# A change to a kernel

A Trainium2 kernel in raw Bass. Each change is traced through the code before it is run; then its result is given, and at the end why.

## The inputs

From the reference program:

~~~python
kernel_name = 'mk_sandwich_d1_jaxref_r8_98fb61'
~~~

The reference program's inputs, by name, type and shape:

~~~text
L0_attn_x: float32 [1, 2048, 128]
L0_attn_W_hg: float32 [256, 128]
L0_attn_W_out: float32 [128, 128]
L0_ffn_wqkv: float32 [2, 128, 1536]
L0_ffn_q_scale: float32 [2, 64]
L0_ffn_k_scale: float32 [2, 64]
L0_ffn_wo: float32 [2, 512, 128]
L0_ffn_ln_g: float32 [2, 128]
L0_ffn_ln_b: float32 [2, 128]
L0_ffn_w1: float32 [2, 128, 682]
L0_ffn_b1: float32 [2, 682]
L0_ffn_w2: float32 [2, 341, 128]
L0_ffn_b2: float32 [2, 128]
~~~

## The kernel

This version passes the check below. Parts that the changes do not touch are left out, as marked.

~~~python
from contextlib import ExitStack
import numpy as np
import concourse.bass as bass
from concourse import mybir
F32 = mybir.dt.float32
F32R = mybir.dt.float32r
BF16 = mybir.dt.bfloat16
I32 = mybir.dt.int32
ALU = mybir.AluOpType
ACT = mybir.ActivationFunctionType
AX = mybir.AxisListType
P = 128
DIM = 128
N = 2048
HEADS, DH, WINDOW = 8, 64, 64
INNER = HEADS * DH
PAIRS = HEADS // 2
HID = int(DIM * 4 * 2 / 3)
DEPTH = 2
TILES = N // P
GT = 4
GROUPS = TILES // GT
GTOK = GT * P
LAST = DEPTH * GROUPS
CHUNKS = [(0, 128), (128, 128), (256, HID - 256)]
TAIL = HID - 256
TABW = 4 * DH
MASKED = -1.0e30
# ... lines 29 to 35 stand in the diff
    t = np.arange(N, dtype=np.float32)
    freqs = (t[:, None] * inv[None, :]).astype(np.float32).astype(np.float64)
    base = ((half + np.float32(0.4 * DH)) / np.float32(1.4 * DH)).astype(np.float32).astype(np.float64)
    power = (t.astype(np.float64) - N // 2) / float(WINDOW // 2)
    scale = base[None, :] ** power[:, None]
    cos, sin = np.cos(freqs), np.sin(freqs)
    both = lambda a, b: np.concatenate([a, b], axis=1)
    q, k = 8.0 * scale, 1.0 / scale
    return np.concatenate([both(cos * q, cos * q), both(sin * q, -sin * q),
                           both(cos * k, cos * k), both(sin * k, -sin * k)], axis=1).astype(np.float32)
def constant_block():
    r, c = np.arange(P)[:, None], np.arange(P)[None, :]
    a = r % WINDOW
    band = (c >= a) & (c <= a + WINDOW)
    first = band & ((r >= WINDOW) | (c >= WINDOW))
    m = lambda ok: np.where(ok, 0.0, MASKED)
    return np.concatenate([np.eye(P), m(band), m(first)], axis=1).astype(np.float32)
def sandwich_kernel(nc, x, w_hg_t, w_out_t, wqkv, wo, ln_g, ln_b, w1, b1, w2, b2,
                    tables, head_scales, consts, out):
    ctx = ExitStack()
    with ctx:
        def sb(name, shape, dt=F32):
            return ctx.enter_context(nc.sbuf_tensor(name, shape, dt))
        def sem(name):
            return ctx.enter_context(nc.semaphore(name))
        group_in = nc.dram_tensor("group_in", (LAST, 1 + GTOK, DIM), F32, kind="Internal").ap()
# ... lines 62 to 75 left out
        wqkv_raw = [sb(f"wqkv_raw{l}", [P, 3 * INNER]) for l in range(DEPTH)]
        wqkv_hi = [sb(f"wqkv_hi{l}", [P, 3 * INNER], F32R) for l in range(DEPTH)]
        w1_raw = [sb(f"w1_raw{l}", [P, 2 * HID]) for l in range(DEPTH)]
        w1_hi = [sb(f"w1_hi{l}", [P, 2 * HID], F32R) for l in range(DEPTH)]
        wqkv_lo = [sb(f"wqkv_lo{l}", [P, 3 * INNER], F32R) for l in range(DEPTH)]
        w1_lo = [sb(f"w1_lo{l}", [P, 2 * HID], F32R) for l in range(DEPTH)]
        wo_sb = [sb(f"wo_sb{l}", [P, 4, DIM]) for l in range(DEPTH)]
        w2_sb = [sb(f"w2_sb{l}", [P, 3, DIM]) for l in range(DEPTH)]
        lngb = [sb(f"lngb{l}", [P, 2]) for l in range(DEPTH)]
        b1_sb = [sb(f"b1_sb{l}", [P, 6]) for l in range(DEPTH)]
        head_scale = sb("head_scale", [P, TABW])
        x_in = sb("x_in", [P, TILES, DIM])
        normed = sb("normed", [P, TILES, DIM])
        act_t_hi = sb("act_t_hi", [P, GTOK], F32R)
        act_t_lo = sb("act_t_lo", [P, GTOK], F32R)
        coef_a = sb("coef_a", [P, GTOK])
        sig_gate = sb("sig_gate", [P, GTOK])
        sig_hidden = sb("sig_hidden", [P, GTOK])
        value_b = sb("value_b", [P, GTOK])
        scan_h = sb("scan_h", [P, GTOK])
        scan_carry = sb("scan_carry", [P, 1])
        h_tok = sb("h_tok", [P, GT, DIM])
        x_res = sb("x_res", [P, GT, DIM])
        tab_raw = sb("tab_raw", [P, GT, TABW])
        tab = sb("tab", [P, GT, TABW])
# ... lines 101 to 107 stand in the diff
        q_even = sb("q_even", [P, PAIRS, P])
        q_odd = sb("q_odd", [P, PAIRS, P])
        k_t = sb("k_t", [P, PAIRS, WINDOW + GTOK])
        v_tok = [sb(f"v_tok{i}", [P, INNER]) for i in range(GT)]
        v_mid = [sb(f"v_mid{i}", [P, INNER]) for i in range(GT)]
        neg_max = [sb(f"neg_max{i}", [P, HEADS]) for i in range(2)]
        row_sum = [sb(f"row_sum{i}", [P, HEADS]) for i in range(2)]
        inv_sum = sb("inv_sum", [P, HEADS])
        probs = sb("probs", [P, HEADS, P])
        probs_t = sb("probs_t", [P, HEADS, P])
        o_tok = sb("o_tok", [P, INNER])
        o_t = sb("o_t", [P, 4, P])
        x_attn = sb("x_attn", [P, GT + 1, DIM])
        x_early = sb("x_early", [P, 2, DIM])
        h2 = sb("h2", [P, GT, DIM])
        h2_t = sb("h2_t", [P, GTOK])
# ... lines 124 to 127 left out
        y_out = sb("y_out", [P, GT, DIM])
        stats = sb("stats", [P, TILES + GT, 6])
        mean_var = sb("mean_var", [P, TILES + GT, 2])
        shift = sb("shift", [P, TILES])
# ... lines 132 to 144 left out
        init_done = sem("init_done")
        consts_in, w_mix_in, w_ffn_in = sem("consts_in"), sem("w_mix_in"), sem("w_ffn_in")
        x_in_done = [sem(f"x_in_done{g}") for g in range(GROUPS)]
        w_big_in, hidden_read, x1_ready = sem("w_big_in"), sem("hidden_read"), sem("x1_ready")
        const_bf, w_mix_split, w_split = sem("const_bf"), sem("w_mix_split"), sem("w_split")
        zero_row, zeros_ready = sem("zero_row"), sem("zeros_ready")
        w_mix_high, w_high = sem("w_mix_high"), sem("w_high")
        xn_ready, xnt_done, xnt_hi, xnt_lo = sem("xn_ready"), sem("xnt_done"), sem("xnt_hi"), sem("xnt_lo")
        hg_done, sig_done, scan_done = sem("hg_done"), sem("sig_done"), sem("scan_done")
        mixed, mix_done, k_carried = sem("mixed"), sem("mix_done"), sem("k_carried")
        mix_act, shift_ready = sem("mix_act"), sem("shift_ready")
        early_moved = sem("early_moved")
        xf_ready, xf_stored = sem("xf_ready"), sem("xf_stored")
        h_in, tab_in = sem("h_in"), sem("tab_in")
        h_first_in, x_res_first = sem("h_first_in"), sem("x_res_first")
        res_in = [sem(f"res_in{i}") for i in range(GT)]
        v_mid_in = [sem(f"v_mid_in{i}") for i in range(GT)]
        tab_ready = sem("tab_ready")
        ht_done, ht_hi, ht_lo = sem("ht_done"), sem("ht_hi"), sem("ht_lo")
# ... lines 164 to 169 stand in the diff
        pv_done, o_ready, ot_done, ot_saved = sem("pv_done"), sem("o_ready"), sem("ot_done"), sem("ot_saved")
        wo_done, xa_ready = sem("wo_done"), sem("xa_ready")
        h2_in, carry_in, h2_ready = sem("h2_in"), sem("carry_in"), sem("h2_ready")
        h2t_done, h2t_saved, h2_split = sem("h2t_done"), sem("h2t_saved"), sem("h2_split")
        up_done, gelu_done, gated_done = sem("up_done"), sem("gelu_done"), sem("gated_done")
        down_done, y_read, y_ready = sem("down_done"), sem("y_read"), sem("y_ready")
        out_ready, stored = sem("out_ready"), sem("stored")
        FIRST_LAYER = 32 * GROUPS
        y_normed = sem("y_normed")
        dve_chain = sem("dve_chain")
        settled = {e.name: sem(f"settled_{e.name}") for e in (mybir.EngineType.SP, mybir.EngineType.DVE, mybir.EngineType.Pool)}
        block = ctx.enter_context(nc.Block())
        def need(eng, s, value):
            if isinstance(value, int) and value <= 0:
                return
            eng.wait_ge(s, value)
            if eng.engine == mybir.EngineType.SP and not isinstance(value, int):
                settle(eng)
        def settle(eng):
            eng.sem_inc(settled[eng.engine.name], 1)
        class At:
            def __init__(self, G, j, back, layer):
# ... lines 192 to 194 left out
                if isinstance(self.t, int):
                    self.valid = 0 <= self.t < DEPTH * TILES
                    self.layer = self.t // TILES
                    self.first = self.t % TILES == 0
                else:
                    self.valid, self.layer, self.first = True, layer, False
        def passes(eng, body, steps=None):
            body(-1, 0)
            body(0, 0)
            for layer in range(DEPTH):
                G0, G1 = GROUPS * layer + 1, GROUPS * (layer + 1) - 1
                if steps:
                    steps.enter()
                with eng.Fori(G0, G1) as G:
                    if steps:
                        steps.at(G - G0, CHAIN[layer])
                    body(G, layer)
                if steps:
                    steps.leave(G1 - G0)
                body(G1, layer)
                body(G1 + 1, layer)
        class Steps:
            def __init__(self, eng, s):
                self.eng, self.sem, self.base, self.n = eng, s, 0, 0
            def mark(self, ins):
                ins.then_inc(self.sem, 1)
                self.n += 1
            def catch_up(self):
                self.eng.wait_ge(self.sem, self.base + self.n)
            def link(self, ins):
                self.mark(ins)
                self.catch_up()
# ... lines 227 to 230 left out
            def leave(self, times):
                assert self.n == self.each, f"a pass of the loop has {self.n} steps"
                self.base, self.n = self.start + times * self.each, 0
        @block.sync
        def _(sp):
# ... lines 236 to 240 left out
            for l in range(DEPTH):
# ... lines 242 to 245 left out
            for l in range(DEPTH):
# ... lines 247 to 252 left out
                for part in range(2):
                    for c, (c0, cn) in enumerate(CHUNKS):
                        src = b1[l][part * HID + c0:part * HID + c0 + cn].rearrange("(p a) -> p a", a=1)
                        sp.dma_start(b1_sb[l][0:cn, 3 * part + c:3 * part + c + 1], src).then_inc(w_ffn_in, 16)
# ... lines 257 to 274 left out
            def load_h2(F):
                need(sp, xa_ready, GT * F + GT)
                need(sp, early_moved, F + 1)
                sp.dma_start(h2[0:1, :, 64:128], x_attn[P - 1:P, 0:GT, 64:128]).then_inc(h2_in, 16)
                sp.dma_start(h2[:, :, 0:64], x_attn[:, 1:GT + 1, 0:64]).then_inc(h2_in, 16)
                sp.dma_start(h2[1:113, :, 64:128], x_attn[0:112, 1:GT + 1, 64:128]).then_inc(h2_in, 16)
                sp.dma_start(h2[113:128, :, 64:128], x_attn[112:127, 1:GT + 1, 64:128]).then_inc(h2_in, 16)
# ... lines 282 to 286 left out
            def store(F, layer):
                if layer == 0:
# ... lines 289 to 292 left out
                else:
                    need(sp, out_ready, F - GROUPS + 1)
                    sp.dma_start(by_group(out)[F - GROUPS], y_out[:, :, :]).then_inc(stored, 16)
                need(sp, carry_in, 16 * (F + 1))
            def store_mixed(g):
                sp.dma_start(tiles_of(group_in[g, 1:1 + GTOK, :]), group_tiles(normed, g)).then_inc(xf_stored, 16)
                if not (isinstance(g, int) and g == GROUPS - 1):
                    src = normed[P - 1:P, GT * g + GT - 1, :]
                    sp.dma_start(group_in[g + 1, 0:1, :], src).then_inc(xf_stored, 16)
# ... lines 302 to 314 left out
            def body(G, layer):
                number = isinstance(G, int)
                for j in range(GT):
                    cur = At(G, j, 0, layer)
                    if j == 0 and not (number and not 0 <= G < LAST - 1):
                        load_tables(G + 1)
                        if layer == 0 or (number and G <= GROUPS):
# ... lines 322 to 325 left out
                    ffn = j == 0 and not (number and G < 1)
                    if ffn:
                        load_h2(G - 1)
                    if cur.valid and not (number and cur.t < GT):
                        load_residual(cur.group, cur.slot)
                    if cur.valid:
                        need(sp, pv_done, cur.t - 3)
                        need(sp, v_saved, cur.t + 1)
                        sp.dma_start(v_mid[cur.slot][0:64, :], v_tok[(cur.slot - 1) % GT][64:128, :]).then_inc(v_mid_in[cur.slot], 16)
                        sp.dma_start(v_mid[cur.slot][64:128, :], v_tok[cur.slot][0:64, :]).then_inc(v_mid_in[cur.slot], 16)
                    if ffn:
                        load_carry(G - 1)
                        if number and G == LAST:
                            store(LAST - 2, DEPTH - 1)
                if not (number and (G < 1 or G == LAST - 1)):
                    store(G - 1, (G - 1) // GROUPS if number else layer)
            passes(sp, body)
            sp.wait_ge(stored, FIRST_LAYER + 16 * GROUPS)
        @block.gpsimd
        def _(pool):
            pool.memset(zeros[:, :], 0.0).then_inc(zeros_ready, 1)
            pool.memset(q_even[:, :, :], 0.0).then_inc(init_done, 1)
            pool.memset(q_odd[:, :, :], 0.0).then_inc(init_done, 1)
            pool.memset(k_t[:, :, 0:WINDOW], 0.0).then_inc(k_carried, 1)
# ... lines 350 to 355 stand in the diff
                pool.wait_ge(w_high, 2 * l + 2)
                pool.tensor_tensor(wqkv_lo[l][:, :], wqkv_raw[l][:, :], wqkv_hi[l][:, :].bitcast(F32), ALU.subtract).then_inc(w_split, 1)
                pool.tensor_tensor(w1_lo[l][:, :], w1_raw[l][:, :], w1_hi[l][:, :].bitcast(F32), ALU.subtract).then_inc(w_split, 1)
            def add_mixed(g):
                if 0 < g < GROUPS - 1:
                    pool.wait_ge(mix_act, g)
                else:
                    pool.wait_ge(mix_done, 1 if g == 0 else 2)
                pool.tensor_tensor(group_tiles(x_in, g), group_tiles(x_in, g), group_tiles(normed, g), ALU.add).then_inc(x1_ready, 1)
            low_parts(0)
            for g in range(GROUPS):
                add_mixed(g)
            def scale_table(G, j):
                pool.wait_ge(tab_in, 32 * (G + 1))
                pool.tensor_tensor(tab[:, j, :], tab_raw[:, j, :], head_scale[:, :], ALU.mult).then_inc(tab_ready, 1)
# ... lines 371 to 376 stand in the diff
                    cur = At(G, j, 0, layer)
                    t = cur.t
                    if cur.valid:
                        pool.wait_ge(q_rot, 2 * (t + 1))
                        pool.wait_ge(k_rot, 2 * (t + 1))
                        need(pool, kt_done, t)
                        pool.tensor_tensor(rot[:, :, 0:32], rot_cos[:, :, 0:32], rot_sin[:, :, 32:64], ALU.add).then_inc(rot_added, 1)
# ... lines 384 to 389 stand in the diff
                        pool.tensor_tensor(rot[:, :, :], rot[:, :, :],
                                           rn[:, 0:2 * HEADS].unsqueeze(2).broadcast_to([P, 2 * HEADS, DH]),
                                           ALU.mult).then_inc(rot_scaled, 1)
                    if cur.valid and cur.slot == 0 and not (number and G < 0):
                        pool.wait_ge(k_saved, t)
                        pool.wait_ge(s_done, 2 * (t - GT + 1))
                        settle(pool)
                        if cur.first:
                            pool.memset(k_t[:, :, 0:WINDOW], 0.0).then_inc(k_carried, 1)
                        else:
                            pool.tensor_copy(k_t[:, :, 0:WINDOW], k_t[:, :, GTOK:GTOK + WINDOW]).then_inc(k_carried, 1)
                    if j == 3 and (G > GROUPS if number else layer == DEPTH - 1):
                        g = G - 1 - GROUPS
                        pool.wait_ge(y_normed, g + 1)
                        pool.tensor_tensor(y_out[:, :, :], y_out[:, :, :], group_tiles(x_in, g), ALU.add).then_inc(out_ready, 1)
            passes(pool, body)
        W_IN = 16 * DEPTH * 12
        @block.tensor
        def _(pe):
# ... lines 409 to 419 left out
            def mixer_project(g):
# ... lines 421 to 423 left out
                for n, b in enumerate((q_bank, k_bank)):
                    cols = slice(n * P, (n + 1) * P)
                    product3(b[:, :], w_hg_hi[:, cols], act_t_hi[:, :], w_hg_lo[:, cols], act_t_lo[:, :],
# ... lines 427 to 454 left out
            def transpose_qk(a):
                pe.wait_ge(rot_scaled, a.t + 1)
                for half, (b, ready) in enumerate(((qt_bank, qt_done), (kt_bank, kt_done))):
                    for p in range(PAIRS):
                        h = half * HEADS + 2 * p
                        last = pe.transpose(b[:, p * P:(p + 1) * P], rot[:, h:h + 2, :].rearrange("p h d -> p (h d)"), ident)
                    last.then_inc(ready, 1)
# ... lines 462 to 467 left out
            def project_qkv(a):
# ... lines 469 to 473 left out
                tok = slice(a.slot * P, (a.slot + 1) * P)
                for n, (b, ready) in enumerate(((q_bank, q_done), (k_bank, k_done), (v_bank, v_done))):
                    w = slice(n * INNER, (n + 1) * INNER)
# ... lines 477 to 479 left out
                    product3(b[:, :], act_t_hi[:, tok], wqkv_hi[a.layer][:, w],
                             act_t_lo[:, tok], wqkv_lo[a.layer][:, w]).then_inc(ready, 1)
# ... lines 482 to 486 left out
            def project_out(a):
                pe.wait_ge(ot_saved, a.t + 1)
                for c in range(4):
                    last = pe.matmul(misc_bank[:, 0:DIM], o_t[:, c, :], wo_sb[a.layer][:, c, :],
# ... lines 491 to 505 left out
            def mix_values(a):
# ... lines 507 to 510 left out
                pe.wait_ge(v_saved, min(a.t + 3, DEPTH * TILES) if isinstance(a.t, int) else a.t + 3)
                for h in range(HEADS):
                    cols = slice(h * DH, (h + 1) * DH)
                    for low, v in ((0, v_mid[a.slot]), (64, v_tok[a.slot])):
                        last = pe.matmul(o_bank[low:low + 64, cols], probs_t[:, h, low:low + 64], v[:, cols],
                                         start=True, stop=True)
                last.then_inc(pv_done, 1)
            def transpose_h2(F):
                pe.wait_ge(h2_ready, F + 1)
                for k in range(GT):
                    last = pe.transpose(h2t_bank[:, k * P:(k + 1) * P], h2[:, k, :], ident)
                last.then_inc(h2t_done, 1)
            def feed_forward(F, layer, t_now):
                taken = min(t_now, DEPTH * TILES) if isinstance(F, int) else t_now
                pe.wait_ge(h2t_saved, 2 * F + 1)
                for c, (c0, cn) in enumerate(CHUNKS):
                    if c == 1:
                        pe.wait_ge(q_rot, 2 * taken)
                        pe.wait_ge(k_rot, 2 * taken)
                        pe.wait_ge(squared, 2 * taken)
                    if c == 2:
                        pe.wait_ge(ot_saved, min(t_now - 3, DEPTH * TILES) if isinstance(F, int) else t_now - 3)
                        pe.wait_ge(xa_ready, min(t_now - 4, DEPTH * TILES) if isinstance(F, int) else t_now - 4)
                        pe.wait_ge(o_ready, min(t_now - 2, DEPTH * TILES) if isinstance(F, int) else t_now - 2)
                    for part, b in enumerate(up_bank[c]):
                        w = slice(part * HID + c0, part * HID + c0 + cn)
                        last = product3(b[0:cn, :], w1_hi[layer][:, w], h2_hi[:, :], w1_lo[layer][:, w], h2_lo[:, :],
                                        (h2_split, F + 1) if c == 0 and part == 0 else None)
                    last.then_inc(up_done, 1)
                for c, (c0, cn) in enumerate(CHUNKS):
                    pe.wait_ge(gated_done, 3 * F + c + 1)
                    for k in range(GT):
                        rows = cn + 1 if c == 2 else cn
                        last = pe.matmul(y_bank[:, k * P:(k + 1) * P], gated[0:rows, c, k * P:(k + 1) * P],
# ... lines 545 to 551 stand in the diff
            pe.wait_ge(w_split, 2)
            transpose_inputs(0)
            def body(G, layer):
                number = isinstance(G, int)
                if number and G == GROUPS - 1:
                    pe.wait_ge(w_high, 2 * DEPTH)
                    pe.wait_ge(w_split, 2 * DEPTH)
                for j in range(GT):
                    cur, prev, mid, done, after = (At(G, j, back, layer) for back in range(5))
                    ffn = j == 2 and not (number and G < 1)
                    if cur.valid:
                        project_qkv(cur)
                    if after.valid:
                        project_out(after)
                    if mid.valid:
                        transpose_probs(mid, 0)
                        transpose_probs(mid, 1)
                    if prev.valid:
                        if j == 3:
                            pe.wait_ge(y_read, G + 1)
                        transpose_qk(prev)
                    if done.valid:
                        transpose_o(done)
                    if mid.valid:
                        mix_values(mid)
                    if prev.valid:
                        pe.wait_ge(q_saved, 2 * (prev.t + 1))
                        pe.wait_ge(k_saved, prev.t + 1)
                    if j == 0 and not (number and not 0 <= G < LAST - 1):
# ... lines 581 to 583 left out
                    if prev.valid:
                        scores(prev, 0)
                        scores(prev, 1)
                    if ffn:
                        feed_forward(G - 1, (G - 1) // GROUPS if number else layer, cur.t + 1 if not number
                                     else min(cur.t + 1, DEPTH * TILES + 4))
            passes(pe, body)
        @block.scalar
        def _(act):
# ... lines 593 to 609 left out
            act.wait_ge(w_big_in, 32 * DEPTH)
            for l in range(DEPTH):
# ... lines 612 to 614 left out
            for n, m in enumerate(mask_bf):
                src = const[:, (n + 1) * P:(n + 2) * P]
                act.copy(m[:, :].rearrange("p (h k) -> p h k", h=GT),
                         src.unsqueeze(1).broadcast_to([P, GT, P])).then_inc(const_bf, 1)
            act.wait_ge(w_ffn_in, W_IN)
            def group_normalise(g, src):
                for k in range(GT):
                    t = GT * g + k
                    last = act.activation(normed[:, t, :], src(k), ACT.Identity, bias=shift[:, t:t + 1], scale=rn[:, t:t + 1])
# ... lines 624 to 639 left out
                    need(act, o_ready, a.t - 1)
                for h in range(4 * half, 4 * half + 4):
                    last = act.activation(probs[:, h, :], s_bank[half][:, (h % 4) * P:(h % 4 + 1) * P], ACT.Exp,
                                          bias=neg_max[a.par][:, h:h + 1], accum_out=row_sum[a.par][:, h:h + 1])
                last.then_inc(exp_done, 1)
            def body(G, layer):
                number = isinstance(G, int)
                for j in range(GT):
                    cur, prev, mid, done = (At(G, j, back, layer) for back in range(4))
                    if mid.valid:
                        exponentials(mid, 0)
                        exponentials(mid, 1)
                    if cur.valid:
                        act.wait_ge(v_done, cur.t + 1)
                        need(act, pv_done, cur.t - 3)
                        if not (number and cur.t < GT):
# ... lines 656 to 662 stand in the diff
                    if mid.valid:
                        act.wait_ge(pt_done, 2 * mid.t + 1)
                        need(act, pv_done, mid.t)
                        act.copy(probs_t[:, 0:4, :], pt_bank[0][:, :].rearrange("p (h t) -> p h t", h=4)).then_inc(pt_saved0, 1)
                        if j == 1:
                            act.wait_ge(pt_done, 2 * mid.t + 2)
                            act.copy(probs_t[:, 4:8, :], pt_bank[1][:, :].rearrange("p (h t) -> p h t", h=4)).then_inc(pt_saved1, 1)
                    if prev.valid:
                        act.wait_ge(qt_done, prev.t + 1)
                        need(act, s_done, 2 * prev.t)
                        act.copy(q_even[0:64, :, :], qt_bank[0:64, :].rearrange("p (c t) -> p c t", c=PAIRS)).then_inc(q_saved, 1)
                        act.copy(q_odd[64:128, :, :], qt_bank[64:128, :].rearrange("p (c t) -> p c t", c=PAIRS)).then_inc(q_saved, 1)
                        act.wait_ge(kt_done, prev.t + 1)
                        if prev.slot == GT - 1:
                            act.wait_ge(k_carried, prev.group + 1)
                        act.copy(k_t[:, :, WINDOW + prev.slot * P:WINDOW + (prev.slot + 1) * P],
                                 kt_bank[:, :].rearrange("p (c t) -> p c t", c=PAIRS)).then_inc(k_saved, 1)
                    if done.valid:
                        act.wait_ge(ot_done, done.t + 1)
                        need(act, wo_done, done.t)
                        act.copy(o_t[:, :, :], misc_bank[:, :].rearrange("p (c t) -> p c t", c=4)).then_inc(ot_saved, 1)
                    if j == 0 and not (number and not 0 <= G < LAST - 1):
                        save_inputs(G + 1)
                    if j == 2 and not (number and G < 1):
                        F = G - 1
                        l = F // GROUPS if number else layer
                        act.wait_ge(h2t_done, F + 1)
                        for dst in (h2_hi, h2_t):
                            act.activation(dst[:, :], h2t_bank[:, :], ACT.Identity, bias=lngb[l][:, 1:2],
# ... lines 692 to 698 left out
        def _(dve):
            steps = Steps(dve, dve_chain)
            link = steps.link
            def newton_seed(cols):
                steps.catch_up()
                steps.mark(dve.tensor_scalar(rn[:, cols].bitcast(I32), nw_x[:, cols].bitcast(I32), -0.5,
                                               float(RSQRT_SEED - 2 ** 30 - 2 ** 22), ALU.mult, ALU.add))
            def cubic_round(cols):
                steps.catch_up()
                link(dve.tensor_tensor(nw_t[:, cols], rn[:, cols], rn[:, cols], ALU.mult))
                link(dve.tensor_tensor(nw_t[:, cols], nw_t[:, cols], nw_x[:, cols], ALU.mult))
                link(dve.scalar_tensor_tensor(nw_t[:, cols], nw_t[:, cols], 5 / 3, nw_t[:, cols], ALU.add, ALU.mult))
                steps.mark(dve.scalar_tensor_tensor(rn[:, cols], nw_t[:, cols], 1.25, rn[:, cols], ALU.add, ALU.mult))
            def newton_square(cols):
                steps.catch_up()
                steps.mark(dve.scalar_tensor_tensor(nw_t[:, cols], rn[:, cols], 27 / 8, rn[:, cols], ALU.mult, ALU.mult))
            def newton_product(cols):
                steps.catch_up()
                steps.mark(dve.tensor_tensor(nw_t[:, cols], nw_t[:, cols], nw_x[:, cols], ALU.mult))
            def newton_update(cols):
                steps.catch_up()
                return dve.scalar_tensor_tensor(rn[:, cols], nw_t[:, cols], 9 / 4, rn[:, cols], ALU.add, ALU.mult)
            def newton_round(cols):
                newton_square(cols)
                newton_product(cols)
                return newton_update(cols)
            def group_stats(g, src):
                for k in range(GT):
                    last = dve.bn_stats(stats[:, GT * g + k, :], src(k))
                return last
            def inverse_deviations(g0, g1):
                cols = slice(GT * g0, GT * g1)
                for t in range(GT * g0, GT * g1):
                    last = dve.bn_aggr(mean_var[:, t, :], stats[:, t, :])
                link(last)
                steps.mark(dve.tensor_scalar(nw_x[:, cols], mean_var[:, cols, 1], LN_EPS, -0.5, ALU.add, ALU.mult))
                newton_seed(cols)
                cubic_round(cols)
                steps.mark(newton_round(cols))
                steps.catch_up()
            def group_shift(g0, g1):
                cols = slice(GT * g0, GT * g1)
                dve.scalar_tensor_tensor(shift[:, cols], mean_var[:, cols, 0], -1.0, rn[:, cols],
                                         ALU.mult, ALU.mult).then_inc(shift_ready, 1)
            def group_normalise(g, src, at=None):
                for k in range(GT):
                    t = GT * (g if at is None else at) + k
                    last = dve.tensor_scalar(normed[:, GT * g + k, :], src(k), mean_var[:, t, 0:1], rn[:, t:t + 1],
                                             ALU.subtract, ALU.mult)
# ... lines 748 to 751 left out
            def mixer_values(g):
                dve.wait_ge(sig_done, 3 * g + 3)
                link(dve.tensor_scalar(sig_hidden[:, :], sig_hidden[:, :], 0.5, None, ALU.min))
                dve.scalar_tensor_tensor(value_b[:, :], q_bank[:, :], 0.0, sig_hidden[:, :], ALU.max, ALU.add).then_inc(hidden_read, 1)
            def mixer_scan(g, carry):
                dve.wait_ge(hidden_read, g + 1)
                link(dve.tensor_tensor(value_b[:, :], value_b[:, :], sig_gate[:, :], ALU.mult))
                need(dve, mixed, g)
                dve.tensor_tensor_scan(scan_h[:, :], coef_a[:, :], value_b[:, :], scan_carry[:, 0:1] if carry else 0.0,
                                       ALU.mult, ALU.add).then_inc(scan_done, 1)
# ... lines 762 to 766 left out
            link(group_stats(0, tile_of(0)))
# ... lines 768 to 772 left out
            link(last)
# ... lines 774 to 787 left out
            link(last)
# ... lines 789 to 795 left out
            link(group_stats(spare, tile_of(0)))
# ... lines 797 to 802 left out
            link(last)
            inverse_deviations(1, GROUPS)
            group_shift(1, GROUPS)
            def split_inputs(G):
                dve.wait_ge(ht_hi, G + 1)
                need(dve, v_done, GT * G)
                dve.tensor_tensor(act_t_lo[:, :], ht_bank[:, :], act_t_hi[:, :].bitcast(F32), ALU.subtract).then_inc(ht_lo, 1)
            split_inputs(0)
            def rotate(a):
                dve.wait_ge(tab_ready, a.t + 1)
                need(dve, rot_added, 2 * a.t)
                for n, (b, ready, done) in enumerate(((q_bank, q_done, q_rot), (k_bank, k_done, k_rot))):
                    dve.wait_ge(ready, a.t + 1)
                    src = b[:, :].rearrange("p (h d) -> p h d", h=HEADS)
                    for m, dst in enumerate((rot_cos, rot_sin)):
                        table = tab[:, a.slot, (2 * n + m) * DH:(2 * n + m + 1) * DH]
                        dve.tensor_tensor(dst[:, n * HEADS:(n + 1) * HEADS, :], src,
# ... lines 820 to 828 stand in the diff
                link(last)
# ... lines 830 to 839 stand in the diff
                                             ALU.subtract, ALU.mult)
                return last
            def save_probs(a):
                dve.wait_ge(pt_done, 2 * a.t + 2)
                need(dve, pv_done, a.t)
                dve.tensor_copy(probs_t[:, 4:8, :], pt_bank[1][:, :].rearrange("p (h t) -> p h t", h=4)).then_inc(pt_saved1, 1)
            def add_residual(a):
                dve.wait_ge(wo_done, a.t + 1)
                if isinstance(a.t, int) and a.t < GT:
                    dve.wait_ge(x_res_first, 16)
                else:
                    dve.wait_ge(res_in[a.slot], 16 * a.group)
                dst = x_early[:, a.slot, :] if a.slot < 2 else x_attn[:, a.slot + 1, :]
                dve.tensor_tensor(dst, misc_bank[:, 0:DIM], x_res[:, a.slot, :], ALU.add).then_inc(xa_ready, 1)
            def row_max(a, half):
                dve.wait_ge(s_done, 2 * a.t + 1 + half)
                need(dve, exp_done, 2 * (a.t - 1))
                src = s_bank[half][:, :].rearrange("p (h k) -> p h k", h=4)
                dve.tensor_reduce(neg_max[a.par][:, 4 * half:4 * half + 4], src, AX.X, ALU.max, negate=True).then_inc(max_ready, 1)
            def invert_sums(a):
                dve.wait_ge(exp_done, 2 * a.t + 2)
                steps.mark(dve.reciprocal(inv_sum[:, :], row_sum[a.par][:, :]))
            def divide_o(a):
                steps.catch_up()
                dve.wait_ge(pv_done, a.t + 1)
                need(dve, ot_done, a.t)
                dve.tensor_tensor(o_tok[:, :].rearrange("p (h d) -> p h d", h=HEADS),
                                  o_bank[:, :].rearrange("p (h d) -> p h d", h=HEADS),
                                  inv_sum[:, :].unsqueeze(2).broadcast_to([P, HEADS, DH]), ALU.mult).then_inc(o_ready, 1)
# ... lines 869 to 871 left out
            def gate(F, layer, c, cn):
                dve.wait_ge(gelu_done, 3 * F + c + 1)
                dve.scalar_tensor_tensor(gated[0:cn, c, :], up_bank[c][0][0:cn, :], b1_sb[layer][0:cn, c:c + 1],
                                         gelu_g[0:cn, c, :], ALU.add, ALU.mult).then_inc(gated_done, 1)
            def place_early(G):
                if not (isinstance(G, int) and G >= LAST):
                    dve.wait_ge(xa_ready, GT * G + 2)
                    dve.tensor_copy(x_attn[:, 1:3, :], x_early[:, :, :]).then_inc(early_moved, 1)
            def finish_group(F, layer):
                dve.wait_ge(down_done, F + 1)
                dve.wait_ge(stored, 16 + 32 * F if layer == 0 else FIRST_LAYER)
                add = dve.tensor_tensor(y[:, :, :], y_bank[:, :].rearrange("p (k d) -> p k d", k=GT),
                                        x_attn[:, 1:GT + 1, :], ALU.add)
                add.then_inc(y_read, 1)
                dve.wait_ge(y_read, F + 2)
                dve.wait_ge(carry_in, 16 * (F + 1))
                place_early(F + 1)
                if layer == 0:
                    dve.nop().then_inc(y_ready, 1)
            def body(G, layer):
                number = isinstance(G, int)
                for j in range(GT):
                    cur, prev, mid, done, after = (At(G, j, back, layer) for back in range(5))
                    norm, ffn = (j == n and not (number and G < 1) for n in (1, 2))
# ... lines 896 to 907 stand in the diff
                        row_max(mid, 1)
                    if cur.valid:
                        rotate(cur)
# ... lines 911 to 955 stand in the diff
                        split_h2(G - 1)
                    if j == 2:
                        if mid.valid:
                            invert_sums(mid)
                            divide_o(mid)
                        for half in range(2):
                            if prev.valid:
                                row_max(prev, half)
                    if ffn:
                        l = (G - 1) // GROUPS if number else layer
                        for c, (c0, cn) in enumerate(CHUNKS):
                            gate(G - 1, l, c, cn)
                        finish_group(G - 1, l)
                    elif j == 2 and number and G == 0:
                        dve.nop().then_inc(y_read, 1)
                        place_early(0)
            passes(dve, body, steps)
def kernel(L0_attn_x, L0_attn_W_hg, L0_attn_W_out, L0_ffn_wqkv, L0_ffn_q_scale, L0_ffn_k_scale, L0_ffn_wo,
# ... lines 974 to 976 left out
    tables = np.tile(rotary_tables().reshape(GROUPS, GT, P, TABW).transpose(0, 2, 1, 3), (DEPTH, 1, 1, 1))
# ... lines 978 to 994 left out
~~~

## The check

Each version is built for the chip and then run in the instruction-level simulator with its race detector on. The run must end, and the outputs must be finite and agree with the reference within bounds. A version can fail by a data race, a semaphore race, a deadlock, NaN or inf, wrong values, a read of memory that it has not written, or a refusal by the build. The simulator fills memory that was never written with NaN and refuses most reads of bytes that still belong to an earlier tile. The race detector takes semaphore waits and drains, with what follows from them, as order. Queue order serves between TensorE's matmuls and transposes, except in the row-tile case below; on another engine it does not order a compute instruction's write after an earlier compute instruction's read, whatever the distance. It also counts as data races, when nothing orders them, two engines on one PSUM bank and 32-partition quadrant, reads included; two matmuls from different row tiles of one tiling mode into one bank and quadrant; and two Pool instructions in which different Q7 cores both read or both write the same 16 partitions, the cores being counted from each operand's start partition. A wait on an engine's compute instruction covers its earlier compute instructions. Most reads of SBUF or PSUM bytes last written under another tensor's name are refused, padding included.

## Change 1, to the kernel above

~~~diff
--- before.py
+++ after.py
@@ -29,7 +29,7 @@
 LN_EPS = 1e-5
 NORM_FLOOR = 1e-24
 RSQRT_SEED = 0x5F3759DF
-CHAIN = {0: 43, 1: 46}
+CHAIN = {0: 5, 1: 6}
 def rotary_tables():
     half = np.arange(0, DH, 2, dtype=np.float32)
     inv = (np.float32(1.0) / np.power(np.float32(10000.0), half / np.float32(DH))).astype(np.float32)
@@ -101,7 +101,10 @@
         sq = sb("sq", [P, 2 * INNER])
         ss = sb("ss", [P, 2 * HEADS])
         rn = sb("rn", [P, 2 * HEADS + GT])
-        nw_x, nw_t = sb("nw_x", [P, 2 * HEADS + GT]), sb("nw_t", [P, 2 * HEADS + GT])
+        nw_x, nw_t = sb("nw_x", [P, TILES + GT]), sb("nw_t", [P, TILES + GT])
+        floored = sb("floored", [P, 2 * HEADS + GT])
+        minus_half = sb("minus_half", [P, 2 * HEADS])
+        limits = sb("limits", [P, 2 * HEADS + GT])
         rot_cos = sb("rot_cos", [P, 2 * HEADS, DH])
         rot_sin = sb("rot_sin", [P, 2 * HEADS, DH])
         rot = sb("rot", [P, 2 * HEADS, DH])
@@ -164,6 +167,9 @@
         q_done, k_done, v_done = sem("q_done"), sem("k_done"), sem("v_done")
         q_rot, k_rot, squared, rn_ready = sem("q_rot"), sem("k_rot"), sem("squared"), sem("rn_ready")
         rot_added, rot_scaled = sem("rot_added"), sem("rot_scaled")
+        ss_ready, ss_floored = sem("ss_ready"), sem("ss_floored")
+        h2_var, h2_floored, h2_dev = sem("h2_var"), sem("h2_floored"), sem("h2_dev")
+        y_var, y_floored, y_dev = sem("y_var"), sem("y_floored"), sem("y_dev")
         qt_done, kt_done, q_saved, k_saved, v_saved = sem("qt_done"), sem("kt_done"), sem("q_saved"), sem("k_saved"), sem("v_saved")
         s_done, max_ready, exp_done = sem("s_done"), sem("max_ready"), sem("exp_done")
         pt_done, pt_saved0, pt_saved1 = sem("pt_done"), sem("pt_saved0"), sem("pt_saved1")
@@ -350,6 +356,9 @@
             pool.memset(v_tok[GT - 1][:, :], 0.0).then_inc(init_done, 1)
             pool.memset(x_attn[:, 0, :], 0.0).then_inc(init_done, 1)
             pool.memset(gated[:, 2, :], 1.0).then_inc(init_done, 1)
+            pool.memset(minus_half[:, :], -0.5).then_inc(init_done, 1)
+            pool.memset(limits[:, 0:2 * HEADS], NORM_FLOOR).then_inc(init_done, 1)
+            pool.memset(limits[:, 2 * HEADS:], LN_EPS).then_inc(init_done, 1)
             pool.wait_ge(w_mix_high, 1)
             pool.tensor_tensor(w_hg_lo[:, :], w_hg_raw[:, :], w_hg_hi[:, :].bitcast(F32), ALU.subtract).then_inc(w_mix_split, 1)
             def low_parts(l):
@@ -371,6 +380,17 @@
             for j in range(GT):
                 scale_table(0, j)
             low_parts(1)
+            def norm_roots(t):
+                pool.wait_ge(ss_ready, t + 1)
+                pool.tensor_tensor(floored[:, 0:2 * HEADS], ss[:, :], limits[:, 0:2 * HEADS], ALU.max).then_inc(ss_floored, 1)
+                pool.wait_ge(ss_floored, t + 1)
+                pool.tensor_tensor(rn[:, 0:2 * HEADS], floored[:, 0:2 * HEADS], minus_half[:, :], ALU.pow).then_inc(rn_ready, 1)
+            def deviation_roots(n, variance_in, floored_in, done):
+                pool.wait_ge(variance_in, n)
+                pool.tensor_tensor(floored[:, 2 * HEADS:], mean_var[:, 0:GT, 1], limits[:, 2 * HEADS:], ALU.add).then_inc(floored_in, 1)
+                pool.wait_ge(floored_in, n)
+                pool.tensor_tensor(rn[:, 2 * HEADS:], floored[:, 2 * HEADS:], minus_half[:, 0:GT], ALU.pow).then_inc(done, 1)
+            pool.wait_ge(init_done, 8)
             def body(G, layer):
                 number = isinstance(G, int)
                 for j in range(GT):
@@ -384,6 +404,12 @@
                         pool.tensor_tensor(rot[:, :, 32:64], rot_cos[:, :, 32:64], rot_sin[:, :, 0:32], ALU.add).then_inc(rot_added, 1)
                     if not (number and not 0 <= G < LAST - 1):
                         scale_table(G + 1, j)
+                    if cur.valid:
+                        norm_roots(t)
+                    if j == 1 and not (number and G < 1):
+                        deviation_roots(G, h2_var, h2_floored, h2_dev)
+                    if j == 3 and (G > GROUPS if number else layer == DEPTH - 1):
+                        deviation_roots(G - GROUPS, y_var, y_floored, y_dev)
                     if cur.valid:
                         pool.wait_ge(rn_ready, t + 1)
                         pool.wait_ge(rot_added, 2 * (t + 1))
@@ -545,7 +571,7 @@
                                          w2_sb[layer][0:rows, c, :], start=(c == 0 and k == 0), stop=(c == 2),
                                          skip_group_check=True)
                 last.then_inc(down_done, 1)
-            pe.wait_ge(init_done, 5)
+            pe.wait_ge(init_done, 8)
             pe.wait_ge(const_bf, 3)
             pe.wait_ge(w_ffn_in, W_IN)
             pe.wait_ge(w_high, 2)
@@ -656,7 +682,7 @@
                             moved = At(G, j, 3, layer)
                             act.wait_ge(v_mid_in[moved.slot], 32 * (moved.group + 1))
                         act.copy(v_tok[cur.slot][:, :], v_bank[:, :]).then_inc(v_saved, 1)
-                        need(act, rn_ready, cur.t)
+                        need(act, ss_ready, cur.t)
                         for n, (b, read) in enumerate(((q_bank, q_rot), (k_bank, k_rot))):
                             act.wait_ge(read, 2 * (cur.t + 1))
                             act.activation(sq[:, n * INNER:(n + 1) * INNER], b[:, :], ACT.Square).then_inc(squared, 1)
@@ -820,9 +846,9 @@
                                           table.unsqueeze(1).broadcast_to([P, HEADS, DH]), ALU.mult).then_inc(done, 1)
             def sum_squares(a):
                 dve.wait_ge(squared, 2 * (a.t + 1))
-                link(dve.tensor_reduce(ss[:, :], sq[:, :].rearrange("p (h d) -> p h d", h=2 * HEADS), AX.X, ALU.add))
-                steps.mark(dve.tensor_scalar(nw_x[:, 0:2 * HEADS], ss[:, :], NORM_FLOOR, -0.5, ALU.max, ALU.mult))
-            def variances(src):
+                need(dve, ss_floored, a.t)
+                dve.tensor_reduce(ss[:, :], sq[:, :].rearrange("p (h d) -> p h d", h=2 * HEADS), AX.X, ALU.add).then_inc(ss_ready, 1)
+            def variances(src, done):
                 settle(dve)
                 for k in range(GT):
                     last = dve.bn_stats(stats[:, k, :], src[:, k, :])
@@ -830,10 +856,9 @@
                 settle(dve)
                 for k in range(GT):
                     last = dve.bn_aggr(mean_var[:, k, :], stats[:, k, :])
-                link(last)
-                steps.mark(dve.tensor_scalar(nw_x[:, 2 * HEADS:], mean_var[:, 0:GT, 1], LN_EPS, -0.5, ALU.add, ALU.mult))
-            def normalise_tiles(dst, src):
-                steps.catch_up()
+                last.then_inc(done, 1)
+            def normalise_tiles(dst, src, ready, n):
+                dve.wait_ge(ready, n)
                 for k in range(GT):
                     col = 2 * HEADS + k
                     last = dve.tensor_scalar(dst[:, k, :], src[:, k, :], mean_var[:, k, 0:1], rn[:, col:col + 1],
@@ -896,12 +921,8 @@
                     final = j == 3 and (GROUPS < G != LAST - 1 if number else layer == DEPTH - 1)
                     if mid.valid and j != 3:
                         row_max(mid, 0)
-                    if prev.valid and j in (1, 2):
-                        newton_product(last_cols)
                     if done.valid and j != 3:
                         invert_sums(done)
-                    if prev.valid and j in (1, 2):
-                        newton_update(last_cols).then_inc(rn_ready, 1)
                     if done.valid and j != 3:
                         divide_o(done)
                     if mid.valid and j != 3:
@@ -911,45 +932,22 @@
                     if after.valid:
                         add_residual(after)
                     if j == 0 and number and G == LAST:
-                        cols = slice(2 * HEADS, 2 * HEADS + GT)
-                        variances(y)
-                        newton_seed(cols)
-                        cubic_round(cols)
-                        steps.mark(newton_round(cols))
+                        variances(y, y_var)
                         dve.wait_ge(stored, FIRST_LAYER + 16 * (LAST - 2 - GROUPS))
-                        normalise_tiles(y_out, y).then_inc(y_normed, 1)
+                        normalise_tiles(y_out, y, y_dev, LAST - 1 - GROUPS).then_inc(y_normed, 1)
                     if mid.valid and j != 1:
                         save_probs(mid)
                     if ffn:
-                        dve.wait_ge(rn_ready, min(cur.t, DEPTH * TILES) if number else cur.t)
-                        normalise_tiles(h2, h2).then_inc(h2_ready, 1)
+                        normalise_tiles(h2, h2, h2_dev, G).then_inc(h2_ready, 1)
                     if cur.valid:
                         sum_squares(cur)
                     if norm:
                         dve.wait_ge(h2_in, 64 * G)
-                        variances(h2)
+                        variances(h2, h2_var)
                     if final:
-                        variances(y)
-                    if cur.valid or norm or final:
-                        cols = slice(0 if cur.valid else 2 * HEADS, 2 * HEADS + (GT if norm or final else 0))
-                        if cur.valid:
-                            need(dve, rot_scaled, cur.t)
-                        else:
-                            dve.wait_ge(rot_scaled, DEPTH * TILES)
-                        newton_seed(cols)
-                        cubic_round(cols)
-                        if cur.valid and j in (0, 1):
-                            newton_square(cols)
-                            last_cols = cols
-                        elif cur.valid:
-                            newton_round(cols).then_inc(rn_ready, 1)
-                        else:
-                            steps.mark(newton_round(cols))
-                    if final:
-                        if cur.valid:
-                            dve.wait_ge(rn_ready, cur.t + 1)
+                        variances(y, y_var)
                         need(dve, stored, FIRST_LAYER + 16 * (G - 1 - GROUPS))
-                        normalise_tiles(y_out, y).then_inc(y_normed, 1)
+                        normalise_tiles(y_out, y, y_dev, G - GROUPS).then_inc(y_normed, 1)
                     if j == 0 and not (number and not 0 <= G < LAST - 1):
                         split_inputs(G + 1)
                     if ffn:
~~~

### Trace

1. Hunks in order.
- CHAIN: 43/46 become 5/6.
- Buffers: `nw_x` and `nw_t` become `TILES + GT` wide; `floored`, `minus_half` and `limits` are new in SBUF.
- Eight semaphores are new: `ss_ready`, `ss_floored`, three for h2 and three for y.
- Pool init: three memsets on `init_done`.
- Pool: `norm_roots`, `deviation_roots` and `wait_ge(init_done, 8)`, then calls to both in the body. They touch `ss`, `mean_var`, `floored` and `rn`.
- PE: `init_done` 5 becomes 8.
- ACT: `need(act, rn_ready, cur.t)` becomes `ss_ready`.
- DVE: `sum_squares`, `variances` and `normalise_tiles` are rewritten, and all Newton calls in the body are removed, with the waits on `rot_scaled` and `rn_ready`.

2. Sizes and init. 2*HEADS+GT = 20 and TILES+GT = 20, so the Newton tiles keep their size; growth is under 250 bytes per partition. The memsets on `init_done` are q_even, q_odd, v_tok, x_attn and gated, plus three, which makes 8. Both printed waits ask for 8. `limits` is written in 0:16 and 16:20, and `minus_half` in 0:16. All reads come after the Pool wait. `floored` is written by `max` or `add` before each `pow`.

3. Chain count. Old layer 0 per pass: sum_squares 2*4=8, inversions 4 (j=0,1,2 for done, j=2 for mid), variances 3, seed plus cubic 5*4=20, squares at j=0,1 2, products at j=1,2 2, rounds at j=2,3 2*2=4. The sum is 43, which matches. New: inversions 4 plus `link(last)` after bn_stats 1 = 5. Layer 1 adds one link for y, so 6. The assert in `leave` is met.

4. Tile numbering. `At` is partly left out. `load_h2(G-1)` at j=0 needs `xa_ready` 4G, and DVE consumes it at j=1, so `after.t` at j=0 must be 4G-1 and cur.t = 4G+j+3. Then body(-1) has t=0 at j=1, and G=7 has t=31 at j=0 with cur invalid later. The condition `cur.slot == 0 and not (number and G < 0)` fits this.

5. Does the `ss`/`sq` handshake hold? At t=0 DVE waits `squared` 2 and reduces, raising ss_ready to 1; Pool takes the max and raises ss_floored to 1. At t=1 ACT rewrites `sq` only after ss_ready 1, and DVE rewrites `ss` after ss_floored 1. At t=31 the values are 31 on both. ACT's dropped `rn_ready` is also covered by its next wait, `q_rot` 2(t+1), which comes from a later DVE instruction. No order is lost there.

6. Pool against itself. The Trainium skill's GPSIMD page says consecutive Pool instructions are no barrier between Q7 cores and asks for a semaphore wait where one reads partitions that a different core wrote; the check takes no queue order on Pool in any case. `max` to `pow` has `wait_ge(ss_floored, t + 1)`. `pow` to the scaling multiply has `wait_ge(rn_ready, t + 1)`, and that wait also puts the `pow` read of `floored` before the next tile's `max`. The write of `rn[:, 0:16]` at t must follow the multiply of t-1. `need(pool, kt_done, t)` means PE transposed t-1 after `rot_scaled` t, so it does.

7. Can the early `rn` write meet startup readers? ACT's `group_normalise` reads `rn` as scale, and DVE writes `rn` and reads it for shift. Pool waits ss_ready 1; DVE raised it after `squared` 2, and ACT squared after its startup work. Both engines are covered.

8. Deviations. `h2_var` is raised on the last bn_aggr at j=1; Pool adds, waits, applies pow and raises h2_dev; DVE waits h2_dev G at j=2. Counts for h2 are G=1..8 on both sides. For y, DVE raises it at G=5, 6, at G=8 j=0 (third) and at G=8 j=3 (fourth). Pool waits G-4 = 1, 2, 3, 4 at j=3 of G=5..8. DVE waits 1, 2, LAST-1-GROUPS=3, 4. All agree.
Reuse of `floored[:, 16:]`, `rn[:, 16:]` and `mean_var` between h2 and y: each next variance signal is raised after DVE waited for the previous `dev` and issued its normalisation. The bn_aggr rewrite follows `link` on bn_stats, which covers the older normalising reads.

9. Deadlock? At G=7 j=3 Pool waits y_var 3, which DVE raises at G=8 j=0. Before it, from G=7 j=3 on, DVE only adds the residuals of tiles 30 and 31 (`wo_done`), where Pool has no part. At j=3 of G=5, DVE waits y_dev 1; Pool must first pass kt_done cur.t, so PE must transpose prev in that step. That needs y_read G+1 (raised at j=2), rot_scaled of prev (previous Pool step) and probabilities whose maxima were raised at j=2. None waits on what DVE does after y_dev. At j=2 DVE waits for Pool's j=1 step, which has its ss_ready and h2_var already and needs only that step's transpose. Tables G+1 are requested by SP at j=0. There is no cycle in the printed waits.

10. Removed catch-ups: does a DVE write after a DVE read lose its order? The candidate is `inv_sum`. At j=2 `divide_o(done)` reads it and `invert_sums(mid)` rewrites it in the same step. In between, `sum_squares(cur)` waits `squared` 2(t+1); ACT squared after `q_rot` from rotate(cur), issued after the division, which covers it.
At G=7 j=2 cur is invalid. The division of 30 precedes `normalise_tiles(...).then_inc(h2_ready, 1)`; PE waits h2_ready, ACT waits h2t_done, and `split_h2` consumes the result. Its own waits are left out and are not touched; the old code had no Newton step at this place either. At G=7 j=1 the bn_stats `link` separates divisions 29 and 30. From j=2 to the next j=0 the waits of step j=3 intervene.

11. Other removed cover. `x_early` is read by place_early at j=2 and rewritten at the next j=1; the `squared` wait at j=3 lies between. `y` is read by normalisation and rewritten at a later j=2, past `down_done`, whose chain starts from later DVE work. `rot_scaled` protected `rn` only, now handled in step 6; `rot_cos`/`rot_sin` keep `rot_added`. `h2` is rewritten in place only after h2_dev, hence after all its bn_stats.

12. Values. The old round with 27/8 and 9/4, after a cubic step that leaves 2/3 of the root, gives (2/3)(9/4-3/4)=1 times x^-1/2. So `pow` by -0.5 of max(ss, floor), or of var+eps, is the same quantity. Bases are positive, so there is no NaN.

13. Legality. All Pool operands are SBUF fp32, start at partition 0, and include no PSUM. The Trainium skill does not say whether Pool's tensor_tensor accepts `ALU.pow`; that is the main unknown.

14. Weighing. No unordered access, count mismatch or cycle was found. The riskiest new access is Pool's write of `rn[:, 0:16]` over the previous tile's multiply, closed by `need(pool, kt_done, t)`. A refusal of pow, or an order hidden in left-out lines, remains possible. The forecast is a pass.

Verdict before the run: it passes the check (chance of passing: 83 in 100).

### Result

The version was refused by the build.

~~~text
AssertionError: tensor_tensor on nc.gpsimd: max with in0 dt.float32, in1 dt.float32 and out dt.float32 has no Pool-engine datapath: with a floating-point out the Pool engine runs only pow, or add, subtract and mult on floating-point inputs (neuron-cc: NCC_IBIR766 "the Pool engine only supports pow/add/subtract/mult for float TensorTensor", or NCC_IXCG966 / NCC_IXCG083 when in0 is a 32- or 64-bit integer); use nc.vector.tensor_tensor
  line 431, in _: passes(pool, body)
  line 208, in passes: body(-1, 0)
  line 408, in body: norm_roots(t)
  line 385, in norm_roots: pool.tensor_tensor(floored[:, 0:2 * HEADS], ss[:, :], limits[:, 0:2 * HEADS], ALU.max).then_inc(ss_floored, 1)
~~~

## Trying a fix

The build says that `tensor_tensor` on `nc.gpsimd` has no datapath for `max` with float32 operands: for a float output Pool runs only pow, add, subtract and mult. Change 1 added `norm_roots`, whose first instruction takes `ALU.max` of `ss` and `limits[:, 0:2 * HEADS]`; `body(-1, 0)` reaches it first. Its `pow`, and the `add` and `pow` of `deviation_roots`, are on the permitted list. The repair must keep the base of `pow` positive on Pool. `ALU.add` with the same `NORM_FLOOR` does so: `ss` is never negative, a zero sum still gives 1e-24, and float32 sums above about 2e-17 are unchanged. A `max` on the vector engine would also serve, but would return part of the moved work there and need another ordered step.

~~~diff
--- before.py
+++ after.py
@@ -383,5 +383,5 @@
             def norm_roots(t):
                 pool.wait_ge(ss_ready, t + 1)
-                pool.tensor_tensor(floored[:, 0:2 * HEADS], ss[:, :], limits[:, 0:2 * HEADS], ALU.max).then_inc(ss_floored, 1)
+                pool.tensor_tensor(floored[:, 0:2 * HEADS], ss[:, :], limits[:, 0:2 * HEADS], ALU.add).then_inc(ss_floored, 1)
                 pool.wait_ge(ss_floored, t + 1)
                 pool.tensor_tensor(rn[:, 0:2 * HEADS], floored[:, 0:2 * HEADS], minus_half[:, :], ALU.pow).then_inc(rn_ready, 1)
~~~

All new Pool operations are then add or pow, both named as legal. Operands, semaphores and counts stay as they were, so the patch adds no order question. Values differ only where a head's sum of squares is near 1e-24, far below what normalised inputs are likely to give. The build stopped before any run, so a race or a cycle of waits could still be hidden; the counts of 5 and 6 and the handshakes hold on the printed lines. Chance of passing: 82 in 100.

The patched version passed the check.

The pass confirms that `ALU.add` is accepted there and that no second fault shows in the check; the patched version was not run on a chip. It cures the fault and keeps the roots on Pool, but gives up the exact clamp: the floor is now added to every sum. "above about 2e-17" is slightly low: at 2e-17 the sum still rounds up, and from about 2.8e-17 it is unchanged. Below that bound a nonzero sum can differ from the clamped one, if only by a rounding, so the values do not differ only near 1e-24. `sum_squares` could take the `max` instead.

## Why change 1 failed

The deciding rule, stated by the build's message, is a limit of one engine in one instruction form: legality depends on engine, form, ALU operation and dtype together, not on operand place and dtype alone. Before the change the floor was a `tensor_scalar` with `ALU.max` on `dve` in `sum_squares`, so the limit on Pool's `tensor_tensor` never touched it.

On a chip. The build refuses this version, so no program exists and nothing reaches a chip.

The trace in hindsight. Step 13 went wrong. It passed "All Pool operands are SBUF fp32, start at partition 0, and include no PSUM" and left open only whether `ALU.pow` is accepted. That checked places and dtypes, then doubted an operation that the message allows, and never asked about `ALU.max` in the `tensor_tensor` of `norm_roots`. Step 5 had walked past that instruction as a handshake.

The printed code gave a hint: every printed Pool `tensor_tensor` in the earlier kernel uses `ALU.subtract`, `ALU.add` or `ALU.mult`, while `ALU.max` appears on DVE. The new `max` and `pow` were both without printed precedent on Pool, and each needed its own legality check. Of the possible refusals step 14 named only that of pow, and its forecast of a pass was wrong.

The patched version keeps the semaphores and counts that the trace examined, and it passed; steps 3, 6, 8 and 9 decided those points and agree with that run.

To carry over. When arithmetic is placed on a Pool `tensor_tensor` with a floating-point output, check each ALU operation against what Pool supports in that form: pow, or add, subtract and mult on floating-point inputs, and no other, so not max.
